# Rescheduling the hand-over from shared expert to routed experts: private sorted-row buffers, an earlier first chunk, shared-expert parts moved behind the chunk loop

A Trainium2 kernel in raw Bass, reviewed for correctness before it was run.

## The reference

~~~python
import numpy as np
import jax
import jax.numpy as jnp
def _softmax(x, axis=-1):
    return jax.nn.softmax(x, axis=axis)
def _gelu(x):
    return jax.nn.gelu(x, approximate=True)
def _silu(x):
    return jax.nn.silu(x)
def _sigmoid(x):
    return jax.nn.sigmoid(x)
def _layernorm(x, axis=-1, eps=1e-05):
    m = jnp.mean(x, axis=axis, keepdims=True)
    v = jnp.var(x, axis=axis, keepdims=True)
    return (x - m) / jnp.sqrt(v + eps)
def _scatter_add(tgt, idx, src, axis=0):
    return tgt.at[idx].add(src)
def _segment_sum(src, seg, n):
    return jax.ops.segment_sum(src, seg, n)
kernel_name = 'mk_xattn_ffn_d1_seqx_r4_cf50e4'
def setup_inputs(seed: int=0):
    np.random.seed(seed)
    _w = jnp.asarray
    def _rec_inputs():
        import jax
        import jax.numpy as jnp
        _rk = jax.random.key(seed)
        x = 7.22e-05 + 1 * jax.random.normal(jax.random.fold_in(_rk, 1), (2, 1024, 256), jnp.float32)
        _lenS = 1024 - jax.random.randint(jax.random.fold_in(_rk, 7), (2,), 0, max(1, 1024 // 4) + 1, jnp.int32)
        _lenS2 = 77 - jax.random.randint(jax.random.fold_in(_rk, 8), (2,), 0, max(1, 77 // 4) + 1, jnp.int32)
        _ctx_1024P = jax.random.normal(jax.random.fold_in(_rk, 11), (2, 16, 256), jnp.float32)
        _ctx_1024c = jax.random.dirichlet(jax.random.fold_in(_rk, 511), 0.3 * jnp.ones((16,), jnp.float32), (2, 77))
        _ctx_1024t = jnp.einsum('bsk,bkd->bsd', _ctx_1024c, _ctx_1024P)
        _ctx_1024t = _ctx_1024t * jax.lax.rsqrt(jnp.mean(jnp.square(_ctx_1024t)) + 1e-12) * 0.953939
        ctx_1024 = 4.13588e-05 + 0.999923 * (_ctx_1024t + 0.3 * jax.random.normal(jax.random.fold_in(_rk, 611), (2, 77, 256), jnp.float32))
        _validS = jnp.arange(1024)[None, :] < _lenS[:, None]
        _validS2 = jnp.arange(77)[None, :] < _lenS2[:, None]
        _causal = jnp.tril(jnp.ones((1024, 1024), dtype=bool))
        mask_1xSxS2_ff0 = jnp.where(jnp.ones((1, 1024, 77), dtype=bool), 0.0, -1000000000.0).astype(jnp.float32)
        return (x, ctx_1024, mask_1xSxS2_ff0)
    x, ctx_1024, mask_1xSxS2_ff0 = _rec_inputs()
    def _L0_xattn_setup():
        import jax, jax.numpy as jnp
        import numpy as np
        INP_SIZE = 256
        D_MODEL = 256
        B, S = (4, 512)
        key = jax.random.key(seed)
        ks = jax.random.split(key, 9)
        q = jax.random.normal(ks[0], (B, S, INP_SIZE), dtype=jnp.float32)
        k = jax.random.normal(ks[1], (B, S, INP_SIZE), dtype=jnp.float32)
        v = jax.random.normal(ks[2], (B, S, INP_SIZE), dtype=jnp.float32)
        mask = jnp.zeros((1, S, S), dtype=jnp.float32)
        kernel_q = jax.random.normal(ks[3], (INP_SIZE, D_MODEL), dtype=jnp.float32) * 0.05
        kernel_k = jax.random.normal(ks[4], (INP_SIZE, D_MODEL), dtype=jnp.float32) * 0.05
        kernel_v = jax.random.normal(ks[5], (INP_SIZE, D_MODEL), dtype=jnp.float32) * 0.05
        bias_q = jax.random.normal(ks[6], (D_MODEL,), dtype=jnp.float32) * 0.05
        bias_k = jax.random.normal(ks[7], (D_MODEL,), dtype=jnp.float32) * 0.05
        bias_v = jax.random.normal(ks[8], (D_MODEL,), dtype=jnp.float32) * 0.05
        return {'q': q, 'k': k, 'v': v, 'mask': mask, 'kernel_q': kernel_q, 'bias_q': bias_q, 'kernel_k': kernel_k, 'bias_k': bias_k, 'kernel_v': kernel_v, 'bias_v': bias_v}
    _L0_xattn_all = _L0_xattn_setup()
    _L0_xattn_in = {k: v for k, v in _L0_xattn_all.items() if k in ('kernel_q', 'bias_q', 'kernel_k', 'bias_k', 'kernel_v', 'bias_v')}
    del _L0_xattn_all
    def _L0_ffn_setup():
        import jax, jax.numpy as jnp
        import numpy as np
        H = 256
        I = 512
        E = 32
        B, S = (4, 512)
        def _grouped_mm(a, w, group_sizes):
            return jax.lax.ragged_dot(a, w, group_sizes)
        def _swiglu(x, gw, uw, dw):
            return jax.nn.silu(x @ gw) * (x @ uw) @ dw
        key = jax.random.key(seed)
        ks = jax.random.split(key, 8)
        scale = 0.02
        inp = {'hidden_states': jax.random.normal(ks[0], (B, S, H), dtype=jnp.float32), 'gate_w': jax.random.normal(ks[1], (H, E), dtype=jnp.float32) * scale, 'shared_gate_w': jax.random.normal(ks[2], (H, I), dtype=jnp.float32) * scale, 'shared_up_w': jax.random.normal(ks[3], (H, I), dtype=jnp.float32) * scale, 'shared_down_w': jax.random.normal(ks[4], (I, H), dtype=jnp.float32) * scale, 'routed_gate_w': jax.random.normal(ks[5], (E, H, I), dtype=jnp.float32) * scale, 'routed_up_w': jax.random.normal(ks[6], (E, H, I), dtype=jnp.float32) * scale, 'routed_down_w': jax.random.normal(ks[7], (E, I, H), dtype=jnp.float32) * scale}
        return inp
    _L0_ffn_all = _L0_ffn_setup()
    _L0_ffn_in = {k: v for k, v in _L0_ffn_all.items() if k in ('gate_w', 'shared_gate_w', 'shared_up_w', 'shared_down_w', 'routed_gate_w', 'routed_up_w', 'routed_down_w')}
    del _L0_ffn_all
    return {'x': x, 'ctx_1024': ctx_1024, 'mask_1xSxS2_ff0': mask_1xSxS2_ff0, 'L0_xattn_kernel_q': _L0_xattn_in['kernel_q'], 'L0_xattn_bias_q': _L0_xattn_in['bias_q'], 'L0_xattn_kernel_k': _L0_xattn_in['kernel_k'], 'L0_xattn_bias_k': _L0_xattn_in['bias_k'], 'L0_xattn_kernel_v': _L0_xattn_in['kernel_v'], 'L0_xattn_bias_v': _L0_xattn_in['bias_v'], 'L0_ffn_gate_w': _L0_ffn_in['gate_w'], 'L0_ffn_shared_gate_w': _L0_ffn_in['shared_gate_w'], 'L0_ffn_shared_up_w': _L0_ffn_in['shared_up_w'], 'L0_ffn_shared_down_w': _L0_ffn_in['shared_down_w'], 'L0_ffn_routed_gate_w': _L0_ffn_in['routed_gate_w'], 'L0_ffn_routed_up_w': _L0_ffn_in['routed_up_w'], 'L0_ffn_routed_down_w': _L0_ffn_in['routed_down_w']}
def reference(x, ctx_1024, mask_1xSxS2_ff0, L0_xattn_kernel_q, L0_xattn_bias_q, L0_xattn_kernel_k, L0_xattn_bias_k, L0_xattn_kernel_v, L0_xattn_bias_v, L0_ffn_gate_w, L0_ffn_shared_gate_w, L0_ffn_shared_up_w, L0_ffn_shared_down_w, L0_ffn_routed_gate_w, L0_ffn_routed_up_w, L0_ffn_routed_down_w):
    import jax
    import jax.numpy as jnp
    def _L0_xattn_ref(q, k, v, mask, kernel_q, bias_q, kernel_k, bias_k, kernel_v, bias_v):
        import jax, jax.numpy as jnp
        import numpy as np
        INP_SIZE = 256
        D_MODEL = 256
        B, S = (4, 512)
        qp = jnp.einsum('bsi,id->bsd', q, kernel_q) + bias_q
        kp = jnp.einsum('bsi,id->bsd', k, kernel_k) + bias_k
        vp = jnp.einsum('bsi,id->bsd', v, kernel_v) + bias_v
        dk = jnp.asarray(kp.shape[-1], dtype=jnp.float32)
        logits = jnp.einsum('bqd,bkd->bqk', qp, kp) / jnp.sqrt(dk)
        logits = logits + mask
        attn = jax.nn.softmax(logits, axis=-1)
        out = jnp.einsum('bqk,bkd->bqd', attn, vp)
        return out
    def _L0_ffn_ref(hidden_states, gate_w, shared_gate_w, shared_up_w, shared_down_w, routed_gate_w, routed_up_w, routed_down_w):
        import jax, jax.numpy as jnp
        import numpy as np
        H = 256
        I = 512
        E = 32
        B, S = (4, 512)
        def _grouped_mm(a, w, group_sizes):
            return jax.lax.ragged_dot(a, w, group_sizes)
        def _swiglu(x, gw, uw, dw):
            return jax.nn.silu(x @ gw) * (x @ uw) @ dw
        b, s, h = hidden_states.shape
        x = hidden_states.reshape(-1, h)
        shared_out = _swiglu(x, shared_gate_w, shared_up_w, shared_down_w)
        logits = x @ gate_w
        topk_ids = jnp.argmax(logits, axis=-1)
        topk_val = jnp.max(logits, axis=-1)
        scores = jax.nn.sigmoid(topk_val)[:, None]
        xs = x * scores
        tokens_per_expert = jnp.zeros((E,), jnp.int32).at[topk_ids].add(1)
        order = jnp.argsort(topk_ids)
        sorted_x = xs[order]
        g = _grouped_mm(sorted_x, routed_gate_w, tokens_per_expert)
        u = _grouped_mm(sorted_x, routed_up_w, tokens_per_expert)
        d = _grouped_mm(jax.nn.silu(g) * u, routed_down_w, tokens_per_expert)
        inv = jnp.argsort(order)
        routed_out = d[inv]
        return (shared_out + routed_out).reshape(b, s, h)
    x = x + _L0_xattn_ref(_layernorm(x, axis=-1), ctx_1024, ctx_1024, mask_1xSxS2_ff0, L0_xattn_kernel_q, L0_xattn_bias_q, L0_xattn_kernel_k, L0_xattn_bias_k, L0_xattn_kernel_v, L0_xattn_bias_v)
    x = x + _L0_ffn_ref(_layernorm(x, axis=-1), L0_ffn_gate_w, L0_ffn_shared_gate_w, L0_ffn_shared_up_w, L0_ffn_shared_down_w, L0_ffn_routed_gate_w, L0_ffn_routed_up_w, L0_ffn_routed_down_w)
    return x
_drawn_inputs = setup_inputs
def setup_inputs(seed=0):
    import zlib
    import numpy as np
    out = dict(_drawn_inputs(seed))
    spreads = {}
    factors = {'L0_xattn_bias_q': 8.0,
     'L0_xattn_bias_k': 64.0,
     'L0_ffn_gate_w': 6.051,
     'L0_ffn_routed_gate_w': 6.013,
     'L0_ffn_routed_up_w': 5.965,
     'L0_ffn_routed_down_w': 5.961,
     'L0_ffn_shared_gate_w': 8.0,
     'L0_ffn_shared_up_w': 8.0,
     'L0_ffn_shared_down_w': 8.0}
    for name, (base, spread) in spreads.items():
        noise = np.random.default_rng([zlib.crc32(name.encode()), seed]).standard_normal(out[name].shape)
        drawn = base * np.exp(spread * noise) if base else spread * noise
        out[name] = jnp.asarray(drawn.astype(out[name].dtype))
    for name, factor in factors.items():
        out[name] = (out[name] * factor).astype(out[name].dtype)
    return out
~~~

## The kernel before

This version passed the check below.

Parts that the change does not touch are left out, as marked.

~~~python
from contextlib import ExitStack
import concourse.bass as bass
from concourse import mybir
ALU = mybir.AluOpType
ACT = mybir.ActivationFunctionType
AX = mybir.AxisListType
F32 = mybir.dt.float32
BF16 = mybir.dt.bfloat16
I32 = mybir.dt.int32
U32 = mybir.dt.uint32
U16 = mybir.dt.uint16
P = 128
def build_cross_attention_moe(nc, x, ctx_in, mask, wq, bq, wk, bk, wv, bv, gate_w,
                              sh_gate_w, sh_up_w, sh_down_w, ex_gate_w, ex_up_w, ex_down_w, out):
    B, S, D = x.shape
    KV = ctx_in.shape[1]
    NE = gate_w.shape[1]
    FF = sh_gate_w.shape[1]
    T = B * S
    NT = T // P
    NTB = S // P
    NU = NT // 2
    KD = D // P
    KF = FF // P
    GT = 512
    QUADS = 4
    LW = P // QUADS
    MAX_CHUNKS = NE + (T - NE) // LW
    STORE = 16
    SLOTS = (MAX_CHUNKS + STORE - 1) // STORE * STORE
    HALVES = 2
    DH = D // HALVES
    HR = P // HALVES
    RING = 6
    ROUNDS = NE // RING
    REST = NE % RING
    SORTED_RING = 4
    EPS = 1e-5
    SCALE = float(D) ** -0.5
    LOG_LW = LW.bit_length() - 1
    assert D == 256 and KD == 2 and GT == 4 * P and REST > 0 and FF == 512
    assert SLOTS < P
    x_t = x.rearrange("b s d -> (b s) d").rearrange("(i p) d -> p i d", p=P)
    out_t = out.rearrange("b s d -> (b s) d").rearrange("(i p) d -> p i d", p=P)
    sorted_rows = nc.dram_tensor("sorted_rows", [T, D], F32, kind="Internal").ap()
    sorted_t = sorted_rows.rearrange("(i p) d -> p i d", p=P)
    slot_rows = nc.dram_tensor("slot_rows", [SLOTS * LW, D], F32, kind="Internal").ap()
    slot_c = slot_rows.rearrange("(c t) (a d) -> c a t d", t=LW, a=HALVES)
    with ExitStack() as st:
        def sb(name, shape, dt=F32):
            return st.enter_context(nc.sbuf_tensor(name, shape, dt))
        def sem(name):
            return st.enter_context(nc.semaphore(name))
        bank = [st.enter_context(nc.psum_tensor(f"bank{i}", [P, 512], F32)) for i in range(8)]
# ... lines 55 to 92 left out
        LATE_WORDS = SLOTS * DH
        late = sb("late", [P, LATE_WORDS])
        late_taken = [0]
        def until_routed(parts, *shape):
            n = 1
            for s_ in shape:
                n *= s_
            a = late_taken[0]
            late_taken[0] += n
            assert late_taken[0] <= LATE_WORDS
            return late[0:parts, a:a + n]
        y_halves = late[:, 0:SLOTS * DH].rearrange("p (c d) -> p c d", c=SLOTS)
        y_all = y_halves[0:HR]
        xnT_first = until_routed(P, 3, KD, GT).rearrange("p (g k t) -> p g k t", g=3, k=KD)
        pair_flat = until_routed(P, 2, 2, KD, P)
        pairT = pair_flat.rearrange("p (a b c d) -> p a b c d", a=2, b=2, c=KD)
        sorted_own = until_routed(P, 4, D).rearrange("p (a d) -> p a d", a=4)
        mask_flat = until_routed(P, B, NTB, KV)
        mask_b = mask_flat.rearrange("p (b i k) -> p b i k", b=B, i=NTB)
        never_early = late[0:HR, late_taken[0]:]
        x1 = sb("x1", [P, NT, D])
        xs_flat = sb("xs_flat", [P, KD * (T + LW)])
        xn = xs_flat[:, 0:NT * D].rearrange("p (i d) -> p i d", i=NT)
        xsT = xs_flat[:].rearrange("p (k t) -> p k t", k=KD)
        tot_first = pair_flat.rearrange("p (w e i) -> p w e i", w=2, e=NE)
        tot, first = tot_first[:, 0], tot_first[:, 1]
        probs = sb("probs", [P, 6, KV])
# ... lines 120 to 153 left out
        done_before = sb("done_before", [P, NE])
        begin_f = sb("begin_f", [P, 1])
        begin = sb("begin", [1, P], I32)
        turn = sb("turn", [1, NE + 1], U16)
        block_n = sb("block_n", [1, 1], I32)
        chunk_end = sb("chunk_end", [1, NE], I32)
        shg = sb("shg", [P, KD, FF])
        shu = sb("shu", [P, KD, FF])
        shd = sb("shd", [P, KF, D])
        ring_gu = sb("ring_gu", [P, RING, 2, KD, FF])
        ring_d = sb("ring_d", [P, RING, KF, D])
        taken[0] = 0
        g_silu = carve(P, P)
        h_r = carve(P, P)
        hT = carve(P, P)
        x_c = sb("x_c", [P, KD, LW])
        y_t = xn
        sorted_pair = [sorted_own[:, 0:2], sorted_own[:, 2:4]] + [
            pair_flat[:, 2 * D * b:2 * D * (b + 1)].rearrange("p (t d) -> p t d", t=2) for b in (0, 1)]
        x_in = [sem(f"x_in{g}") for g in range(4)]
        ctx_q_in = sem("ctx_q_in")
        k_bias_in = sem("k_bias_in")
        v_in = sem("v_in")
        mask_in = sem("mask_in")
        gate_in = sem("gate_in")
        shared_in = sem("shared_in")
        gu_in = [sem(f"gu_in{s}") for s in range(RING)]
        d_in = [sem(f"d_in{s}") for s in range(RING)]
        zeros_out = sem("zeros_out")
        scattered = sem("scattered")
        sorted_in = [sem(f"sorted_in{g}") for g in range(SORTED_RING)]
        y_stored = sem("y_stored")
        y_in = [sem(f"y_in{u}") for u in range(NU)]
        out_done = sem("out_done")
        pool_step = sem("pool_step")
        dve_step = sem("dve_step")
        consts = sem("consts")
        prep_pe = sem("prep_pe")
        prep_act = sem("prep_act")
        prep_dve = sem("prep_dve")
# ... lines 194 to 239 left out
        y_ready = sem("y_ready")
        sum_ready = sem("sum_ready")
        pool_waited = sem("pool_waited")
        PARTS = "p (t n) -> p t n"
        FLAT = "p a b -> p (a b)"
        FREE1 = 1
        FREE2 = 2
        EARLY_PARTS = {t: t - 7 for t in range(7, NU + 6)}
        LATE = len(EARLY_PARTS)
        def shared_banks(n):
            if n == 3 * KF:
                return bank[4], bank[5]
            return (bank[6], bank[7]) if n < 2 * KF or n % 2 else (bank[2], bank[3])
        def chunk_count(eng):
            return eng.value_load(chunk_end[0:1, NE - 1:NE], min_val=NE, max_val=MAX_CHUNKS)
        def block_count(eng):
            return eng.value_load(block_n[0:1, 0:1], min_val=(NE - 1) // STORE, max_val=(MAX_CHUNKS - 1) // STORE)
        block = st.enter_context(nc.Block())
        @block.sync
        def _(sp):
            def load_gate_up(e, s):
                sp.dma_start(ring_gu[:, s, 0], ex_gate_w[bass.ds(e, 1)].rearrange("a (p k) f -> p (a k) f", p=P)).then_inc(gu_in[s], 16)
                sp.dma_start(ring_gu[:, s, 1], ex_up_w[bass.ds(e, 1)].rearrange("a (p k) f -> p (a k) f", p=P)).then_inc(gu_in[s], 16)
            def load_down(e, s):
                sp.dma_start(ring_d[:, s], ex_down_w[bass.ds(e, 1)].rearrange("a (p m) d -> p (a m) d", p=P)).then_inc(d_in[s], 16)
            def load_rows(dst, src, done):
                sp.dma_start(dst, src.rearrange("(k p) d -> p k d", p=P)).then_inc(done, 16)
            def load_bias(dst, src, done):
                sp.dma_start(dst[:], src.rearrange("(a d) -> a d", a=1)).then_inc(done, 16)
            sp.dma_start(ctx_sb, ctx_in.rearrange("b k d -> k b d")).then_inc(ctx_q_in, 16)
            load_rows(wq_sb, wq, ctx_q_in)
            load_rows(wk_sb, wk, k_bias_in)
            load_bias(bk_row, bk, k_bias_in)
            load_bias(bq_row, bq, k_bias_in)
            sp.dma_start(x1[:, 0:4], x_t[:, 0:4]).then_inc(x_in[0], 16)
            load_rows(wv_sb, wv, v_in)
            load_bias(bv_row, bv, v_in)
            sp.dma_start(mask_sb, mask[0].rearrange("(i p) k -> p i k", p=P)).then_inc(mask_in, 16)
            for g in range(1, 4):
                sp.dma_start(x1[:, 4 * g:4 * g + 4], x_t[:, 4 * g:4 * g + 4]).then_inc(x_in[g], 16)
            sp.dma_start(gate_sb[:], gate_w.rearrange("(k p) e -> p k e", p=P)).then_inc(gate_in, 16)
            sp.dma_start(shg[:], sh_gate_w.rearrange("(k p) f -> p k f", p=P)).then_inc(shared_in, 16)
            sp.dma_start(shu[:], sh_up_w.rearrange("(k p) f -> p k f", p=P)).then_inc(shared_in, 16)
            sp.dma_start(shd[:], sh_down_w.rearrange("(m p) d -> p m d", p=P)).then_inc(shared_in, 16)
            for s in range(RING):
                load_gate_up(s, s)
                load_down(s, s)
            sp.wait_ge(consts, 9)
            sp.dma_start(slot_rows[NE * LW:].rearrange("(p r) d -> p r d", p=P),
                         zeros[:].to_broadcast([P, (SLOTS - NE) * LW // P, D])).then_inc(zeros_out, 16)
            sp.wait_ge(scattered, 16 * NT)
            sp.wait_ge(slot_ready, 2)
            for u in range(NU):
                b = u % SORTED_RING
                if u >= SORTED_RING:
                    sp.wait_ge(sortedT_done, u - SORTED_RING + 1)
                sp.dma_start(sorted_pair[b], sorted_t[:, 2 * u:2 * u + 2]).then_inc(sorted_in[b], 16)
            sp.wait_ge(table_ready, 3)
            def refill(e, s):
                end = sp.value_load(chunk_end[0:1, bass.ds(e, 1)], min_val=1, max_val=MAX_CHUNKS)
                sp.wait_ge(u_done, end + FREE1)
                load_gate_up(e + RING, s)
                sp.wait_ge(down_done, end)
                load_down(e + RING, s)
            with sp.Fori(0, ROUNDS - 1) as it:
                for s in range(RING):
                    refill(RING * it + s, s)
            for s in range(REST):
                refill(RING * (ROUNDS - 1) + s, s)
            for u in range(NU):
                sp.wait_ge(sum_ready, u + 1)
                sp.dma_start(out_t[:, 2 * u:2 * u + 2], x1[:, 2 * u:2 * u + 2]).then_inc(out_done, 16)
            sp.wait_ge(out_done, 16 * NU)
        @block.gpsimd
        def _(pool):
            steps = [0]
            def step(ins):
                steps[0] += 1
                ins.then_inc(pool_step, 1)
                pool.wait_ge(pool_step, steps[0])
            g_ = nc.gpsimd
            step(g_.memset(ident[:], 0.0))
            g_.affine_select(out=ident[:], in_=ident[:], compare_op=ALU.not_equal, fill=1.0, base=0,
                             pattern=[[-1, P]], channel_multiplier=1).then_inc(consts, 1)
            g_.memset(ones_row[:], 1.0).then_inc(consts, 1)
            g_.memset(power[:], -0.5).then_inc(consts, 1)
            g_.memset(zeros[:], 0.0).then_inc(consts, 1)
            pool.wait_ge(consts, 4)
            def rstd_1(g):
                a = 4 * g
                pool.wait_ge(ln1_stats, 4 * g + 4)
                step(g_.tensor_scalar(var1[:, a:a + 4], mv1[:, a:a + 4, 1], EPS, None, ALU.add))
                step(g_.tensor_tensor(rstd1[:, a:a + 4], var1[:, a:a + 4], power[:, 0:4], ALU.pow))
                step(g_.tensor_tensor(shift1[:, a:a + 4], mv1[:, a:a + 4, 0], rstd1[:, a:a + 4], ALU.mult))
                g_.tensor_scalar(shift1[:, a:a + 4], shift1[:, a:a + 4], -1.0, None, ALU.mult).then_inc(rstd1_ready, 1)
            rstd_1(0)
            rstd_1(1)
            g_.memset(ones_bf[:], 1.0).then_inc(consts, 1)
            step(g_.memset(before[:], 0.0))
            g_.affine_select(out=before[:], in_=before[:], compare_op=ALU.is_ge, fill=1.0, base=0,
                             pattern=[[-1, P]], channel_multiplier=1).then_inc(consts, 1)
            g_.iota(iota_row[:], pattern=[[1, P]], base=0, channel_multiplier=0,
                    allow_small_or_imprecise_dtypes=True).then_inc(consts, 1)
            g_.iota(iota_p[:], pattern=[[0, 1]], base=0, channel_multiplier=1,
                    allow_small_or_imprecise_dtypes=True).then_inc(consts, 1)
            g_.memset(ones_scan[:], 1.0).then_inc(consts, 1)
            rstd_1(2)
            rstd_1(3)
            def rstd_2(u):
                a = 2 * u
                pool.wait_ge(ln2_stats, 2 * u + 2)
                step(g_.tensor_scalar(var2[:, a:a + 2], mv2[:, a:a + 2, 1], EPS, None, ALU.add))
                g_.tensor_tensor(rstd2[:, a:a + 2], var2[:, a:a + 2], power[:, 0:2], ALU.pow).then_inc(rstd2_ready, 1)
            def scores(u):
                a = 2 * u
                pool.wait_ge(tanh_ready, u + 1)
                g_.tensor_scalar(score[:, a:a + 2], half_tanh[:, a:a + 2], 0.5, 0.5, ALU.mult, ALU.add).then_inc(score_ready, 1)
            for t in range(4, NU + 7):
                if 0 <= t - 4 < NU:
                    rstd_2(t - 4)
                if 0 <= t - 7 < NU:
                    scores(t - 7)
            pool.wait_ge(xs_ready, NT)
            pool.wait_ge(pos_ready, 1)
            for i in range(NT):
                g_.indirect_dma_start(
                    out=sorted_rows, out_offset=bass.IndirectOffsetOnAxis(ap=pos[:, i:i + 1], axis=0),
                    in_=xn[:, i, :], in_offset=None).then_inc(scattered, 16)
            pool.wait_ge(scattered, 16 * NT)
            g_.memset(xsT[:, :, T:T + LW], 0.0).then_inc(xsT_ready, 1)
            pool.wait_ge(table_ready, 3)
            g_.memset(never_early, 0.0)
            pool.wait_ge(begin_ready, 1)
            pool.wait_ge(xsT_ready, NU + 1)
            n_chunks = chunk_count(pool)
            blocks = block_count(pool)
            with pool.Fori(0, n_chunks) as c:
                col = pool.value_load(begin[0:1, bass.ds(c, 1)], min_val=0, max_val=T)
                pool.wait_ge(x0_used, c + FREE1)
                g_.tensor_copy(x_c[:, 0], xsT[:, 0, bass.ds(col, LW)]).then_inc(x0_part, 1)
                pool.wait_ge(u_done, c + FREE1)
                g_.tensor_copy(x_c[:, 1], xsT[:, 1, bass.ds(col, LW)]).then_inc(x1_part, 1)
            pool.wait_ge(y_stored, HALVES * 16 * (blocks + 1))
            pool.sem_inc(pool_waited, 1)
            for i in range(NT):
                g_.indirect_dma_start(
                    out=y_t[:, i, :], out_offset=None, in_=slot_rows,
                    in_offset=bass.IndirectOffsetOnAxis(ap=slot_i[:, i:i + 1], axis=0)).then_inc(y_in[i // 2], 16)
        @block.vector
        def _(dve):
            v = nc.vector
# ... lines 391 to 395 left out
            def layer_stats(u, stats, mv, done):
                a = 2 * u
                steps[0] += 1
                v.bn_stats(stats[:, a], x1[:, a]).then_inc(dve_step, 1)
                step(v.bn_stats(stats[:, a + 1], x1[:, a + 1]))
                for i in (a, a + 1):
                    v.bn_aggr(mv[:, i], stats[:, i]).then_inc(done, 1)
            def stage_mask(u):
# ... lines 404 to 408 left out
                step(v.tensor_tensor(probs[:, c:c + 2], bank[1][:, 0:2 * KV].rearrange(PARTS, t=2),
                                     mask_b[:, a // NTB, a % NTB:a % NTB + 2], ALU.add))
                v.tensor_reduce(nmax[:, a:a + 2], probs[:, c:c + 2], AX.X, ALU.max, negate=True).then_inc(scores_ready, 1)
            def stage_x1(u):
                a = 2 * u
# ... lines 414 to 417 left out
                for j in (0, 1):
                    v.scalar_tensor_tensor(out=x1[:, a + j], in0=bank[3][:, j * D:(j + 1) * D],
                                           scalar=rsum[:, a + j:a + j + 1], in1=x1[:, a + j],
                                           op0=ALU.mult, op1=ALU.add).then_inc(x1_ready, 1)
                dve.wait_ge(x1_ready, 2 * u + 2)
                layer_stats(u, stats2, mv2, ln2_stats)
# ... lines 424 to 430 left out
            def stage_top(u):
                a = 2 * u
                dve.wait_ge(gate_ready, u + 1)
                for j in (0, 1):
                    g = bank[5][:, j * NE:(j + 1) * NE]
                    step(v.max(top8[:, a + j], g))
                    v.max_index(idx8[:, a + j], top8[:, a + j], g).then_inc(top_ready, 1)
            def shared_h(n):
                h = h_s[:, n // KF % 2, n % KF]
                g, u = shared_banks(n)
                dve.wait_ge(sh_tanh, n + 1)
                step(v.scalar_tensor_tensor(out=h, in0=h, scalar=1.0, in1=g[:], op0=ALU.add, op1=ALU.mult))
                v.scalar_tensor_tensor(out=h, in0=h, scalar=0.5, in1=u[:], op0=ALU.mult, op1=ALU.mult).then_inc(sh_h, 1)
            def shared_residual(w):
                dve.wait_ge(sh_down, w + 1)
                rows = x1[:, 2 * w:2 * w + 2]
                v.tensor_tensor(rows, bank[4 + w % 2][:].rearrange(PARTS, t=2), rows, ALU.add).then_inc(residual_ready, 1)
            dve.wait_ge(prep_pe, 1)
            v.tensor_copy(ctxT.rearrange("p k n -> p (k n)"), bank[6][:, 0:KD * B * KV]).then_inc(prep_dve, 1)
# ... lines 450 to 459 left out
            for b in range(B):
                v.tensor_tensor(mask_b[:, b], mask_sb,
                                bias_k[:, b * KV:(b + 1) * KV].rearrange("p (a k) -> p a k", a=1).to_broadcast([P, NTB, KV]),
                                ALU.add).then_inc(prep_dve, 1)
            for u in (3, 4):
                dve.wait_ge(x_in[u // 2], 16)
# ... lines 466 to 482 left out
            dve.wait_ge(top_ready, NT)
            dve.wait_ge(consts, 9)
            step(v.tensor_copy(expert_f[:], idx8[:, :, 0]))
            v.tensor_tensor(onehot[:], iota_row[:, 0:NE].rearrange("p (a e) -> p a e", a=1).to_broadcast([P, NT, NE]),
# ... lines 487 to 505 left out
            steps[0] += 1
            v.tensor_tensor_scan(chunk_cum[:], ones_scan[:, 0:NE], chunk_f[:], 0.0, ALU.mult, ALU.add).then_inc(dve_step, 1)
            step(v.scalar_tensor_tensor(out=padding[:], in0=chunk_f[:], scalar=float(LW), in1=count_f[:],
                                        op0=ALU.mult, op1=ALU.subtract))
# ... lines 510 to 514 left out
            step(v.tensor_tensor(slot_f[:], slot_f[:], pos_f[:], ALU.add))
            v.tensor_copy(slot_i[:], slot_f[:]).then_inc(slot_ready, 1)
            step(v.tensor_scalar(done_before[:], chunk_cum[:], iota_p[:], None, ALU.is_le))
            step(v.tensor_tensor(done_before[:], done_before[:], padding[:], ALU.mult))
            step(v.tensor_reduce(begin_f[:], done_before[:], AX.X, ALU.add))
            v.scalar_tensor_tensor(out=begin_f[:], in0=iota_p[:], scalar=float(LW), in1=begin_f[:],
                                   op0=ALU.mult, op1=ALU.subtract).then_inc(slot_ready, 1)
            step(v.tensor_scalar(block_n[:], chunk_cum[0:1, NE - 1:NE], -1.0, None, ALU.add))
            step(v.tensor_scalar(block_n[:], block_n[:], STORE.bit_length() - 1, None, ALU.arith_shift_right))
            v.tensor_copy(chunk_end[:], chunk_cum[0:1]).then_inc(table_ready, 1)
            v.memset(turn[:, 0:1], 1).then_inc(table_ready, 1)
            v.tensor_scalar(turn[:, 1:NE + 1], chunk_cum[0:1], 1.0, None, ALU.add).then_inc(table_ready, 1)
            shared_residual(0)
            shared_residual(1)
            for n in range(LATE, 3 * KF):
                shared_h(n)
            for w in range(2, NU - 2):
                shared_residual(w)
            dve.wait_ge(begin_done, 1)
            v.tensor_scalar(begin[:], bank[1][0:1, 0:P], float(T), None, ALU.min).then_inc(begin_ready, 1)
            def gated(c):
                dve.wait_ge(silu_done, c + 1 + FREE1)
                dve.wait_ge(u_done, c + 1 + FREE1)
                dve.wait_ge(hT_ready, c + FREE1)
                rows = "p (f m) -> p m f"
                v.tensor_tensor(h_r.rearrange("p (m f) -> p m f", m=KF), g_silu.rearrange(rows, m=KF),
                                bank[1][:, 0:P].rearrange(rows, m=KF), ALU.mult).then_inc(h_ready, 1)
            def turn_h(c):
                dve.wait_ge(h_ready, c + 1 + FREE1)
                v.transpose(hT, h_r).then_inc(hT_ready, 1)
            def sum_y(c):
                dve.wait_ge(y_taken, c + 1 + FREE2)
                sums = y_all[:, bass.ds(c, 1)].rearrange("p c d -> p (c d)")
                other = y_halves[HR:P, bass.ds(c, 1)].rearrange("p c d -> p (c d)")
                v.tensor_tensor(sums, other, sums, ALU.add).then_inc(y_ready, 1)
            n_chunks = chunk_count(dve)
            shared_h(3 * KF)
            gated(0)
            turn_h(0)
            gated(1)
            dve.wait_ge(down_done, 1)
            turn_h(1)
            with dve.Fori(2, n_chunks) as c:
                gated(c)
                dve.wait_ge(down_done, c)
                turn_h(c)
                sum_y(c - 2)
            sum_y(n_chunks - 2)
            sum_y(n_chunks - 1)
            for n in range(3 * KF + 1, 4 * KF):
                shared_h(n)
            for u in range(NU):
                if u >= NU - 2:
                    shared_residual(u)
                    dve.wait_ge(residual_ready, u + 1)
                dve.wait_ge(y_in[u], 32)
                v.tensor_tensor(x1[:, 2 * u:2 * u + 2], x1[:, 2 * u:2 * u + 2], y_t[:, 2 * u:2 * u + 2], ALU.add).then_inc(sum_ready, 1)
        @block.scalar
        def _(act):
            a_ = nc.scalar
            act.wait_ge(prep_pe, 2)
            a_.copy(wqT.rearrange("p k n -> p (k n)"), bank[7][:]).then_inc(prep_act, 1)
            act.wait_ge(prep_pe, 3)
            a_.copy(bq_wide.rearrange("p k n -> p (k n)"), bank[4][:, 0:KD * P]).then_inc(prep_act, 1)
            def normalise(u):
                act.wait_ge(rstd1_ready, u // 2 + 1)
                for i in (0, 1):
                    n = 2 * u + i
                    a_.activation(xn[:, n], x1[:, n], ACT.Identity, bias=shift1[:, n:n + 1],
                                  scale=rstd1[:, n:n + 1]).then_inc(xn_ready, 1)
            def keep_normT(u):
                act.wait_ge(normT_done, u + 1)
                if u >= 2:
                    act.wait_ge(logits_ready, u - 1)
                a_.copy(pairT[:, u % 2].rearrange("p j k c -> p (j k c)"), bank[0][:]).then_inc(pairT_ready, 1)
            def exponentials(u):
                act.wait_ge(scores_ready, u + 1)
# ... lines 592 to 595 left out
            def keep_probsT(u):
                act.wait_ge(probsT_done, u + 1)
                if u >= 2:
                    act.wait_ge(av_ready, u - 1)
                a_.copy(pT[:, u % 2].rearrange("p j c -> p (j c)"), bank[2][0:KV, 0:2 * P]).then_inc(pT_ready, 1)
            def keep_norm2T(u):
                act.wait_ge(norm2T_done, u + 1)
# ... lines 603 to 611 left out
            act.wait_ge(prep_pe, 6)
            a_.mul(qk[:].rearrange("p k n -> p (k n)"), bank[2][:, 0:KD * B * KV], SCALE).then_inc(prep_act, 1)
            def scaled(u):
                act.wait_ge(score_ready, u + 1)
                act.wait_ge(norm2T_done, u + 1)
                for n in (2 * u, 2 * u + 1):
                    a_.activation(xn[:, n], xn[:, n], ACT.Copy, scale=score[:, n:n + 1]).then_inc(xs_ready, 1)
            def shared_tanh(n):
                act.wait_ge(sh_gu, n + 1)
                if n % KF == 0 and n >= 2 * KF:
                    act.wait_ge(sh_down, 2 * (n // KF - 2) + 2)
                a_.activation(h_s[:, n // KF % 2, n % KF], shared_banks(n)[0][:], ACT.Tanh, scale=0.5).then_inc(sh_tanh, 1)
            for t in range(2, NU + 8):
                if 0 <= t - 3 < NU:
# ... lines 626 to 634 left out
                if t == 3:
                    act.wait_ge(prep_pe, 7)
                    a_.copy(v_sb[:].rearrange("p k n -> p (k n)"), bank[3][0:KV, 0:B * D]).then_inc(prep_act, 1)
                if 0 <= t - 8 < NU:
                    scaled(t - 8)
                if 0 <= t - 7 < NU:
                    top_tanh(t - 7)
                if t in EARLY_PARTS:
                    shared_tanh(EARLY_PARTS[t])
            for n in range(LATE, 3 * KF):
                shared_tanh(n)
            act.wait_ge(xsT_ready, 1)
            for u in range(NU):
                act.wait_ge(sortedT_done, u + 1)
                a_.copy(xsT[:, :, 2 * P * u:2 * P * (u + 1)].rearrange("p k (j c) -> p j k c", j=2),
                        bank[6 + u % 2][:].rearrange("p (j k c) -> p j k c", j=2, k=KD)).then_inc(xsT_ready, 1)
            def silu(c):
                act.wait_ge(g_done, c + 1)
                act.wait_ge(h_ready, c + FREE1)
                a_.activation(g_silu, bank[0][:, 0:P], ACT.Silu).then_inc(silu_done, 1)
            def take_y(c):
                act.wait_ge(down_done, c + 1)
                a_.copy(y_halves[:, bass.ds(c, 1)].rearrange("p c d -> p (c d)"), bank[2][:, 0:DH]).then_inc(y_taken, 1)
            def store_y(b, a):
                act.dma_start(slot_c[bass.ds(STORE * b, STORE), a].rearrange("c t d -> t c d"),
                              y_all[a * LW:(a + 1) * LW, bass.ds(STORE * b, STORE)]).then_inc(y_stored, 16)
            act.wait_ge(table_ready, 3)
            n_chunks = chunk_count(act)
            blocks = block_count(act)
            shared_tanh(3 * KF)
            act.wait_ge(zeros_out, 16)
            for j in range(STORE):
                silu(j)
                if j:
                    take_y(j - 1)
            with act.Fori(1, blocks) as b:
                for j in range(STORE):
                    silu(STORE * b + j)
                    take_y(STORE * b + j - 1)
                    if j == 3:
                        act.wait_ge(y_ready, STORE * b)
                    if j in (3, 8):
                        store_y(b - 1, j // 8)
            with act.Fori(STORE * blocks, n_chunks) as c:
                silu(c)
                take_y(c - 1)
            take_y(n_chunks - 1)
            act.wait_ge(y_ready, STORE * blocks)
            for a in range(HALVES):
                store_y(blocks - 1, a)
            act.wait_ge(y_ready, n_chunks)
            for a in range(HALVES):
                store_y(blocks, a)
            for n in range(3 * KF + 1, 4 * KF):
                shared_tanh(n)
        @block.tensor
        def _(pe):
            te = nc.tensor
            for credit in (y_taken, y_taken, silu_done, h_ready, hT_ready, x0_used, u_done):
                pe.sem_inc(credit, FREE1)
            pe.wait_ge(consts, 3)
            pe.wait_ge(ctx_q_in, 16 * 2)
            for k in range(KD):
                for b in range(B):
                    c = (k * B + b) * KV
                    ins = te.transpose(bank[6][:, c:c + KV], ctx_sb[:, b, k * P:(k + 1) * P], ident[0:KV, 0:KV])
            ins.then_inc(prep_pe, 1)
            for dk in range(KD):
# ... lines 703 to 794 left out
            pe.wait_ge(prep_dve, 4)
            def shared_up(n):
                g, m = n // KF, n % KF
                if 1 <= n < 2 * KF:
# ... lines 799 to 806 left out
                ins.then_inc(sh_gu, 1)
            def shared_down(w):
                pe.wait_ge(sh_h, KF * (w // 2 + 1))
                if w >= 2:
                    pe.wait_ge(residual_ready, w - 1)
                for j in (0, 1):
                    c = (2 * (w % 2) + j) * P
# ... lines 814 to 817 left out
            for t in range(2, NU + 7):
# ... lines 819 to 838 left out
                if t in EARLY_PARTS:
                    shared_up(EARLY_PARTS[t])
            pe.wait_ge(onehot_ready, 1)
            pe.wait_ge(consts, 9)
            te.matmul(bank[0][:], before[:], onehot[:].rearrange("p i e -> p (i e)"), start=True, stop=True)
            te.matmul(bank[1][:], ones_bf[:], onehot[:].rearrange("p i e -> p (i e)"), start=True, stop=True).then_inc(ranks_ready, 1)
            shared_down(0)
            shared_down(1)
            for n in range(LATE, 3 * KF):
                shared_up(n)
            shared_down(2)
            shared_down(3)
            shared_down(4)
            def sorted_transposes(u):
                b = u % SORTED_RING
                pe.wait_ge(sorted_in[b], 16 * (u // SORTED_RING + 1))
                if u >= 2:
                    pe.wait_ge(xsT_ready, u)
                transpose_parts(bank[6 + u % 2], sorted_pair[b].rearrange("p j (c k) -> p j k c", k=KD), sortedT_done)
            for u in range(SORTED_RING):
                sorted_transposes(u)
            shared_down(5)
            pe.wait_ge(slot_ready, 2)
            te.matmul(bank[1][0:1, 0:P], begin_f[:], ident[:], start=True, stop=True).then_inc(begin_done, 1)
            for u in range(SORTED_RING, NU):
                sorted_transposes(u)
            pe.wait_ge(residual_ready, NU - 2)
            shared_up(3 * KF)
            def gate_up(w, s):
                def part(g, k):
                    for q in range(QUADS):
                        ins = te.matmul(bank[g][q * LW:(q + 1) * LW, 0:P], x_c[:, k],
                                        ring_gu[:, s, g, k, q * P:(q + 1) * P], start=(k == 0), stop=(k == KD - 1))
                    return ins
                pe.wait_ge(x0_part, w)
                pe.wait_ge(silu_done, w)
                part(0, 0)
                pe.wait_ge(x1_part, w)
                part(0, 1).then_inc(g_done, 1)
                pe.wait_ge(h_ready, w)
                part(1, 0).then_inc(x0_used, 1)
                part(1, 1).then_inc(u_done, 1)
            def down_of(w, s):
                pe.wait_ge(hT_ready, w)
                pe.wait_ge(y_taken, w)
                for m in range(HALVES):
                    for half in range(HALVES):
                        for a in range(HALVES):
                            r = half * HR + a * LW
                            f = HALVES * half + m
                            ins = te.matmul(bank[2][r:r + LW, 0:DH], hT[:, f * LW:(f + 1) * LW],
                                            ring_d[:, s, f, a * DH:(a + 1) * DH],
                                            start=(m == 0), stop=(m == HALVES - 1))
                ins.then_inc(down_done, 1)
            n_chunks = chunk_count(pe)
            def turn_of(e):
                return nc.values_load(turn[0:1, bass.ds(e, 1)], engines=(mybir.EngineType.PE,), min_val=1, max_val=MAX_CHUNKS + 1,
                                      skip_runtime_bounds_check_because="unsigned, a running sum of chunks with at least one for each expert")
            def other_chunks(w, end, s, landed):
                pe.wait_ge(d_in[s], landed)
                with pe.If(w + 1 < end):
                    with pe.Fori(w + 1, end) as more:
                        gate_up(more, s)
                        down_of(more, s)
# ... lines 903 to 924 left out
                    other_chunks(w, end, s, 16 * it + 16)
                    w, end = next_expert(end, RING * it + s, s, 16 * it + (16 if s + 1 < RING else 32))
                carry(w, end)
            w, end = carried()
            for s in range(REST):
                other_chunks(w, end, s, 16 * ROUNDS + 16)
                if s + 1 < REST:
                    w, end = next_expert(end, RING * ROUNDS + s, s, 16 * ROUNDS + 16)
            down_of(n_chunks + 1, REST - 1)
            shared_up(3 * KF + 1)
            pe.wait_ge(y_taken, n_chunks + FREE2)
            shared_up(3 * KF + 2)
            shared_up(3 * KF + 3)
            shared_down(6)
            shared_down(7)
    return nc
_INS = ["x", "ctx_1024", "mask_1xSxS2_ff0", "L0_xattn_kernel_q", "L0_xattn_bias_q", "L0_xattn_kernel_k",
        "L0_xattn_bias_k", "L0_xattn_kernel_v", "L0_xattn_bias_v", "L0_ffn_gate_w",
        "L0_ffn_shared_gate_w", "L0_ffn_shared_up_w", "L0_ffn_shared_down_w",
        "L0_ffn_routed_gate_w", "L0_ffn_routed_up_w", "L0_ffn_routed_down_w"]
def kernel(**inputs):
    import numpy as _np
    import concourse.bacc as _bacc
    from concourse import mybir as _mybir
    from concourse.bass_utils import run_bass_kernel_spmd as _run
    nc = _bacc.Bacc("TRN2", target_bir_lowering=False, num_devices=1)
    arrays, args = {}, []
    for name in _INS:
        a = _np.ascontiguousarray(inputs[name])
        arrays[f"in_{name}_dram"] = a
        args.append(nc.dram_tensor(f"in_{name}_dram", a.shape, _mybir.dt.from_np(a.dtype), kind="ExternalInput").ap())
    shape = inputs["x"].shape
    args.append(nc.dram_tensor("out_0_dram", shape, _mybir.dt.float32, kind="ExternalOutput").ap())
# ... lines 958 to 961 left out
~~~

## The change

The change shortens the stretch between routing and the first routed chunk. Each pair of sorted token tiles gets its own SBUF buffer and semaphore, so all eight loads go out without waiting for transposes, and Pool gathers chunk 0 as soon as the first 256 sorted columns are in place. The start-table matmul moves earlier, and a dummy Silu loads the activation table ahead of the loop. The last two thirds-group down projections and all of token group 3 move behind the chunk loop, so the loop's small buffers now sit in the second half of the shared hidden buffer.

~~~diff
--- before.py
+++ after.py
@@ -33,9 +33,8 @@
     HR = P // HALVES
     RING = 6
     ROUNDS = NE // RING
     REST = NE % RING
-    SORTED_RING = 4
     EPS = 1e-5
     SCALE = float(D) ** -0.5
     LOG_LW = LW.bit_length() - 1
     assert D == 256 and KD == 2 and GT == 4 * P and REST > 0 and FF == 512
@@ -105,9 +104,9 @@
         y_all = y_halves[0:HR]
         xnT_first = until_routed(P, 3, KD, GT).rearrange("p (g k t) -> p g k t", g=3, k=KD)
         pair_flat = until_routed(P, 2, 2, KD, P)
         pairT = pair_flat.rearrange("p (a b c d) -> p a b c d", a=2, b=2, c=KD)
-        sorted_own = until_routed(P, 4, D).rearrange("p (a d) -> p a d", a=4)
+        sorted_own = until_routed(P, NT, D).rearrange("p (a d) -> p a d", a=NT)
         mask_flat = until_routed(P, B, NTB, KV)
         mask_b = mask_flat.rearrange("p (b i k) -> p b i k", b=B, i=NTB)
         never_early = late[0:HR, late_taken[0]:]
         x1 = sb("x1", [P, NT, D])
@@ -161,16 +160,15 @@
         shu = sb("shu", [P, KD, FF])
         shd = sb("shd", [P, KF, D])
         ring_gu = sb("ring_gu", [P, RING, 2, KD, FF])
         ring_d = sb("ring_d", [P, RING, KF, D])
-        taken[0] = 0
+        taken[0] = KF * GT
         g_silu = carve(P, P)
         h_r = carve(P, P)
         hT = carve(P, P)
+        warm = sb("warm", [1, 1])
         x_c = sb("x_c", [P, KD, LW])
         y_t = xn
-        sorted_pair = [sorted_own[:, 0:2], sorted_own[:, 2:4]] + [
-            pair_flat[:, 2 * D * b:2 * D * (b + 1)].rearrange("p (t d) -> p t d", t=2) for b in (0, 1)]
         x_in = [sem(f"x_in{g}") for g in range(4)]
         ctx_q_in = sem("ctx_q_in")
         k_bias_in = sem("k_bias_in")
         v_in = sem("v_in")
@@ -180,9 +178,9 @@
         gu_in = [sem(f"gu_in{s}") for s in range(RING)]
         d_in = [sem(f"d_in{s}") for s in range(RING)]
         zeros_out = sem("zeros_out")
         scattered = sem("scattered")
-        sorted_in = [sem(f"sorted_in{g}") for g in range(SORTED_RING)]
+        sorted_in = [sem(f"sorted_in{u}") for u in range(NU)]
         y_stored = sem("y_stored")
         y_in = [sem(f"y_in{u}") for u in range(NU)]
         out_done = sem("out_done")
         pool_step = sem("pool_step")
@@ -245,11 +243,10 @@
         FREE1 = 1
         FREE2 = 2
         EARLY_PARTS = {t: t - 7 for t in range(7, NU + 6)}
         LATE = len(EARLY_PARTS)
+        DOWNS_FIRST = 4
         def shared_banks(n):
-            if n == 3 * KF:
-                return bank[4], bank[5]
             return (bank[6], bank[7]) if n < 2 * KF or n % 2 else (bank[2], bank[3])
         def chunk_count(eng):
             return eng.value_load(chunk_end[0:1, NE - 1:NE], min_val=NE, max_val=MAX_CHUNKS)
         def block_count(eng):
@@ -287,14 +284,10 @@
             sp.wait_ge(consts, 9)
             sp.dma_start(slot_rows[NE * LW:].rearrange("(p r) d -> p r d", p=P),
                          zeros[:].to_broadcast([P, (SLOTS - NE) * LW // P, D])).then_inc(zeros_out, 16)
             sp.wait_ge(scattered, 16 * NT)
-            sp.wait_ge(slot_ready, 2)
             for u in range(NU):
-                b = u % SORTED_RING
-                if u >= SORTED_RING:
-                    sp.wait_ge(sortedT_done, u - SORTED_RING + 1)
-                sp.dma_start(sorted_pair[b], sorted_t[:, 2 * u:2 * u + 2]).then_inc(sorted_in[b], 16)
+                sp.dma_start(sorted_own[:, 2 * u:2 * u + 2], sorted_t[:, 2 * u:2 * u + 2]).then_inc(sorted_in[u], 16)
             sp.wait_ge(table_ready, 3)
             def refill(e, s):
                 end = sp.value_load(chunk_end[0:1, bass.ds(e, 1)], min_val=1, max_val=MAX_CHUNKS)
                 sp.wait_ge(u_done, end + FREE1)
@@ -369,17 +362,21 @@
             g_.memset(xsT[:, :, T:T + LW], 0.0).then_inc(xsT_ready, 1)
             pool.wait_ge(table_ready, 3)
             g_.memset(never_early, 0.0)
             pool.wait_ge(begin_ready, 1)
-            pool.wait_ge(xsT_ready, NU + 1)
             n_chunks = chunk_count(pool)
             blocks = block_count(pool)
-            with pool.Fori(0, n_chunks) as c:
+            def take_x(c, col):
+                pool.wait_ge(x0_used, c + FREE1)
+                g_.tensor_copy(x_c[:, 0], xsT[:, 0, col]).then_inc(x0_part, 1)
+                pool.wait_ge(u_done, c + FREE1)
+                g_.tensor_copy(x_c[:, 1], xsT[:, 1, col]).then_inc(x1_part, 1)
+            pool.wait_ge(xsT_ready, 2)
+            take_x(0, slice(0, LW))
+            pool.wait_ge(xsT_ready, NU + 1)
+            with pool.Fori(1, n_chunks) as c:
                 col = pool.value_load(begin[0:1, bass.ds(c, 1)], min_val=0, max_val=T)
-                pool.wait_ge(x0_used, c + FREE1)
-                g_.tensor_copy(x_c[:, 0], xsT[:, 0, bass.ds(col, LW)]).then_inc(x0_part, 1)
-                pool.wait_ge(u_done, c + FREE1)
-                g_.tensor_copy(x_c[:, 1], xsT[:, 1, bass.ds(col, LW)]).then_inc(x1_part, 1)
+                take_x(c, bass.ds(col, LW))
             pool.wait_ge(y_stored, HALVES * 16 * (blocks + 1))
             pool.sem_inc(pool_waited, 1)
             for i in range(NT):
                 g_.indirect_dma_start(
@@ -527,12 +524,12 @@
             shared_residual(0)
             shared_residual(1)
             for n in range(LATE, 3 * KF):
                 shared_h(n)
-            for w in range(2, NU - 2):
-                shared_residual(w)
             dve.wait_ge(begin_done, 1)
             v.tensor_scalar(begin[:], bank[1][0:1, 0:P], float(T), None, ALU.min).then_inc(begin_ready, 1)
+            for w in range(2, DOWNS_FIRST):
+                shared_residual(w)
             def gated(c):
                 dve.wait_ge(silu_done, c + 1 + FREE1)
                 dve.wait_ge(u_done, c + 1 + FREE1)
                 dve.wait_ge(hT_ready, c + FREE1)
@@ -547,9 +544,8 @@
                 sums = y_all[:, bass.ds(c, 1)].rearrange("p c d -> p (c d)")
                 other = y_halves[HR:P, bass.ds(c, 1)].rearrange("p c d -> p (c d)")
                 v.tensor_tensor(sums, other, sums, ALU.add).then_inc(y_ready, 1)
             n_chunks = chunk_count(dve)
-            shared_h(3 * KF)
             gated(0)
             turn_h(0)
             gated(1)
             dve.wait_ge(down_done, 1)
@@ -560,16 +556,30 @@
                 turn_h(c)
                 sum_y(c - 2)
             sum_y(n_chunks - 2)
             sum_y(n_chunks - 1)
-            for n in range(3 * KF + 1, 4 * KF):
-                shared_h(n)
-            for u in range(NU):
-                if u >= NU - 2:
-                    shared_residual(u)
+            def sum_tokens(u):
+                if u >= DOWNS_FIRST:
                     dve.wait_ge(residual_ready, u + 1)
                 dve.wait_ge(y_in[u], 32)
-                v.tensor_tensor(x1[:, 2 * u:2 * u + 2], x1[:, 2 * u:2 * u + 2], y_t[:, 2 * u:2 * u + 2], ALU.add).then_inc(sum_ready, 1)
+                rows = x1[:, 2 * u:2 * u + 2]
+                v.tensor_tensor(rows, rows, y_t[:, 2 * u:2 * u + 2], ALU.add).then_inc(sum_ready, 1)
+            for w in range(DOWNS_FIRST, NU - 2):
+                shared_residual(w)
+            last = 3 * KF
+            shared_h(last)
+            sum_tokens(0)
+            shared_h(last + 1)
+            sum_tokens(1)
+            shared_h(last + 2)
+            sum_tokens(2)
+            sum_tokens(3)
+            shared_h(last + 3)
+            sum_tokens(4)
+            sum_tokens(5)
+            for w in range(NU - 2, NU):
+                shared_residual(w)
+                sum_tokens(w)
         @block.scalar
         def _(act):
             a_ = nc.scalar
             act.wait_ge(prep_pe, 2)
@@ -642,8 +652,13 @@
                 if t in EARLY_PARTS:
                     shared_tanh(EARLY_PARTS[t])
             for n in range(LATE, 3 * KF):
                 shared_tanh(n)
+            act.wait_ge(table_ready, 3)
+            n_chunks = chunk_count(act)
+            blocks = block_count(act)
+            act.wait_ge(consts, 1)
+            a_.activation(warm[:], ident[0:1, 0:1], ACT.Silu)
             act.wait_ge(xsT_ready, 1)
             for u in range(NU):
                 act.wait_ge(sortedT_done, u + 1)
                 a_.copy(xsT[:, :, 2 * P * u:2 * P * (u + 1)].rearrange("p k (j c) -> p j k c", j=2),
@@ -657,12 +672,8 @@
                 a_.copy(y_halves[:, bass.ds(c, 1)].rearrange("p c d -> p (c d)"), bank[2][:, 0:DH]).then_inc(y_taken, 1)
             def store_y(b, a):
                 act.dma_start(slot_c[bass.ds(STORE * b, STORE), a].rearrange("c t d -> t c d"),
                               y_all[a * LW:(a + 1) * LW, bass.ds(STORE * b, STORE)]).then_inc(y_stored, 16)
-            act.wait_ge(table_ready, 3)
-            n_chunks = chunk_count(act)
-            blocks = block_count(act)
-            shared_tanh(3 * KF)
             act.wait_ge(zeros_out, 16)
             for j in range(STORE):
                 silu(j)
                 if j:
@@ -684,9 +695,9 @@
                 store_y(blocks - 1, a)
             act.wait_ge(y_ready, n_chunks)
             for a in range(HALVES):
                 store_y(blocks, a)
-            for n in range(3 * KF + 1, 4 * KF):
+            for n in range(3 * KF, 4 * KF):
                 shared_tanh(n)
         @block.tensor
         def _(pe):
             te = nc.tensor
@@ -845,26 +856,22 @@
             shared_down(0)
             shared_down(1)
             for n in range(LATE, 3 * KF):
                 shared_up(n)
+            pe.wait_ge(slot_ready, 2)
+            te.matmul(bank[1][0:1, 0:P], begin_f[:], ident[:], start=True, stop=True).then_inc(begin_done, 1)
             shared_down(2)
             shared_down(3)
-            shared_down(4)
+            pe.wait_ge(table_ready, 3)
+            n_chunks = chunk_count(pe)
             def sorted_transposes(u):
-                b = u % SORTED_RING
-                pe.wait_ge(sorted_in[b], 16 * (u // SORTED_RING + 1))
+                pe.wait_ge(sorted_in[u], 16)
                 if u >= 2:
                     pe.wait_ge(xsT_ready, u)
-                transpose_parts(bank[6 + u % 2], sorted_pair[b].rearrange("p j (c k) -> p j k c", k=KD), sortedT_done)
-            for u in range(SORTED_RING):
+                transpose_parts(bank[6 + u % 2], sorted_own[:, 2 * u:2 * u + 2].rearrange("p j (c k) -> p j k c", k=KD),
+                                sortedT_done)
+            for u in range(NU):
                 sorted_transposes(u)
-            shared_down(5)
-            pe.wait_ge(slot_ready, 2)
-            te.matmul(bank[1][0:1, 0:P], begin_f[:], ident[:], start=True, stop=True).then_inc(begin_done, 1)
-            for u in range(SORTED_RING, NU):
-                sorted_transposes(u)
-            pe.wait_ge(residual_ready, NU - 2)
-            shared_up(3 * KF)
             def gate_up(w, s):
                 def part(g, k):
                     for q in range(QUADS):
                         ins = te.matmul(bank[g][q * LW:(q + 1) * LW, 0:P], x_c[:, k],
@@ -889,9 +896,8 @@
                             ins = te.matmul(bank[2][r:r + LW, 0:DH], hT[:, f * LW:(f + 1) * LW],
                                             ring_d[:, s, f, a * DH:(a + 1) * DH],
                                             start=(m == 0), stop=(m == HALVES - 1))
                 ins.then_inc(down_done, 1)
-            n_chunks = chunk_count(pe)
             def turn_of(e):
                 return nc.values_load(turn[0:1, bass.ds(e, 1)], engines=(mybir.EngineType.PE,), min_val=1, max_val=MAX_CHUNKS + 1,
                                       skip_runtime_bounds_check_because="unsigned, a running sum of chunks with at least one for each expert")
             def other_chunks(w, end, s, landed):
@@ -930,12 +936,13 @@
                 other_chunks(w, end, s, 16 * ROUNDS + 16)
                 if s + 1 < REST:
                     w, end = next_expert(end, RING * ROUNDS + s, s, 16 * ROUNDS + 16)
             down_of(n_chunks + 1, REST - 1)
-            shared_up(3 * KF + 1)
+            for w in range(DOWNS_FIRST, NU - 2):
+                shared_down(w)
             pe.wait_ge(y_taken, n_chunks + FREE2)
-            shared_up(3 * KF + 2)
-            shared_up(3 * KF + 3)
+            for n in range(3 * KF, 4 * KF):
+                shared_up(n)
             shared_down(6)
             shared_down(7)
     return nc
 _INS = ["x", "ctx_1024", "mask_1xSxS2_ff0", "L0_xattn_kernel_q", "L0_xattn_bias_q", "L0_xattn_kernel_k",
~~~

## The check

The check is the build for the chip, then a run in the instruction-level simulator with its race detector on. The run must end, and the outputs must be finite and agree with the reference within bounds. The ways it can end:

A. it passes
B. a data race: two accesses to the same memory (SBUF, PSUM or DRAM) that nothing orders, a PSUM bank conflict among them
C. a semaphore race: a wait that different increments can meet, or an increment or clear that is not ordered with a wait and can change what the wait sees
D. deadlock or hang: instructions wait on each other for ever, whether the build finds the cycle, the simulator stops, or the run times out
E. NaN or inf turns up in an output or on the way
F. wrong values: finite, but they differ from the reference by more than the check allows
G. a read of memory that was never written or still holds another tile's data, or an access out of bounds
H. the build refuses the kernel: no space, an operand or instruction that the hardware rules do not allow, or a check of the builder such as low-precision accumulation
I. the chip stops the program with an error

## The review, before the run

**PSUM banks 6 and 7 at the start of the sorted transposes (least trusted).** `LATE` is 7, so parts n = 7..11 run late. `shared_banks(11)` gives `(bank[6], bank[7])`. ACT reads bank 6 in `shared_tanh(11)`. DVE reads banks 6 and 7 in `shared_h(11)`. Then `sorted_transposes(0)` and `(1)` write the same two banks from PE.

In the old order PE ran `shared_down(4)` first. Its `pe.wait_ge(sh_h, KF * (w // 2 + 1))` is `sh_h >= 12`, so `shared_h(11)` had finished. The new code moves `shared_down(4)` behind the chunk loop. These PE waits remain after `shared_up(11)` was issued:
- `slot_ready >= 2` and `table_ready >= 3`. DVE raises both before it begins `shared_h(7)`.
- `shared_down(2)` and `(3)`: `sh_h >= 8`, and `residual_ready >= 1` and `>= 2`. DVE runs residuals 0 and 1 before `shared_h(7)`.
- `sorted_in[0] >= 16`. Its chain is SP, `scattered`, then Pool's waits on `xs_ready` and `pos_ready`. None of these contains a late shared part.
- `if u >= 2: pe.wait_ge(xsT_ready, u)`, which does not apply to u = 0 or 1.

The reuse wait of `shared_up(11)` lies in omitted lines. It can cover at most earlier parts (n = 9 for this pair of banks), never part 11 itself. `begin_ready` does follow `shared_h(11)` on DVE, but only Pool waits on it, and PE sees that only through `x0_part`, after all the transposes.

So nothing orders PE's write of bank 6 after the reads by `shared_tanh(11)` and `shared_h(11)`, nor its write of bank 7 after the DVE read. The scatter and reload probably take longer than the five late parts, so the values may well come out right in one run. A detector that goes by ordering still sees the conflict. The Trainium skill's "PSUM — Partial Sum Buffer" page also says bank sharing must be guarded by a semaphore.

**Checked and found safe.**
- Late region: 3072 + 1024 + 4096 + 1232 = 9424 words, within 12288. `never_early` starts at 9424 and still covers the remainder.
- `sorted_own` becomes y chunks 32..63. ACT writes y only after all eight `sortedT_done` waits.
- Dropping SP's `slot_ready` wait is fine, because the loads no longer touch `pair_flat`, which `tot`/`first` alias.
- `sorted_in[u]` receives exactly one increment of 16, against a wait for 16.
- Chunk 0: every expert owns at least one chunk, so `done_before` is 0 and `begin[0]` is 0. `slice(0, LW)` matches. `xsT_ready >= 2` means the memset plus the copy of columns 0..255.
- `taken[0] = KF * GT`, assuming `h_s` starts at the carve base: the loop buffers fall in `h_s[:, 1]`. `shared_down(3)` finishes reading it before `g_done` lets `silu(0)` write. Group 2 in `h_s[:, 0]` survives the loop. Group 3 rewrites `h_s[:, 1]` only after `y_taken >= n_chunks + FREE2`.
- Bank 1: the begin matmul follows `slot_ready >= 2`. `gate_up` overwrites it only after `begin_ready` has passed through Pool and `x0_part`.
- Banks 4 and 5: downs 4 and 5 wait for residual counts 3 and 4, which DVE reaches before the loop.
- Part 12 now uses banks 2 and 3, after all y have been taken.
- Tail: `sum_tokens(0..3)` gets its ordering because `shared_residual(5)` waits on `sh_down >= 6`, and PE waited `residual_ready >= 4` before that. Later ones wait explicitly. The y gathers do not depend on the parts that follow them, so no cycle appears.
- `warm`: `consts >= 1` is met by the `ident` select, the first of Pool's in-order increments. The tile is never read.
- Register loads on PE and ACT follow `table_ready >= 3`.
- Arithmetic is unchanged apart from order in time.

Chances: A 0.12, B 0.78, C 0.02, D 0.03, E 0.01, F 0.01, G 0.01, H 0.02, I 0.00

Forecast: B.

## The result

The version failed with a data race.

~~~text
PsumBankConflict: PSUM bank conflict (core 0): PE WRITE(bank6) and the earlier DVE READ(bank6) both use PSUM bank 6, partitions 0-31, and nothing orders them: the earlier instruction is DVE instruction #213 and engine PE is only synchronized with DVE instructions through #210. Two engines may not access one 2048-byte PSUM bank within the same 32-partition quadrant at the same time, reads included and whether or not their bytes overlap (here partitions 0-127 on DVE and 0-127 on PE): the bank is one single-ported RAM per partition and the hardware does not arbitrate. On trn2 the NEFF runs to completion and NRT reports TRAINIUM_NC_ERROR_TYPE_PSUM_COLLISION (NRT_EXEC_COMPLETED_WITH_ERR, code 1004), a colliding read can return corrupted data and a colliding Activation or DVE write is mostly dropped; measured for every pairing of a PE write, an Activation read or write and a DVE read or write in one block, clean across quadrants and across banks. Order the two with a semaphore wait, or put them on different banks. (neuron-cc's scheduler fences such pairs, in a pass concourse does not run; Tile serializes the accesses to each PSUM bank.)
Prior Instruction I-988 : DVE TensorScalarPtr wait:S[sh_tanh]>=12 out=[dt.float32@h_place_set+1536:[[4096, 128], [1, 512]]] in=[dt.float32@h_place_set+1536:[[4096, 128], [1, 512]], 1, dt.float32@bank6_set:[[512, 128], [1, 512]]] op0=AluOpType.add reverse0=False op1=AluOpType.mult reverse1=False apply_transpose=False is_tensor_scalar_addr=False is_scalar_tensor_tensor=True is_tensor_tensor_scan=False negate_second_output=False  update:S[dve_step]++1
Current Instruction I-2332 :  PE Matmult wait:S[sorted_in0]>=16 out=[dt.float32@bank6_set:[[512, 128], [1, 128]]] in=[dt.float32@ident_set:[[128, 128], [1, 128]], dt.float32@late_set+4096:[[12288, 128], [2, 128]]] start_tensor_calc=True stop_tensor_calc=True is_transpose=True tile_size=(128, 128) tile_position=(0, 0) 
~~~

## The repair

A later version passed the same check. Against the failing version:

~~~diff
--- before.py
+++ after.py
@@ -857,18 +857,19 @@
             shared_down(1)
             for n in range(LATE, 3 * KF):
                 shared_up(n)
             pe.wait_ge(slot_ready, 2)
             te.matmul(bank[1][0:1, 0:P], begin_f[:], ident[:], start=True, stop=True).then_inc(begin_done, 1)
             shared_down(2)
             shared_down(3)
             pe.wait_ge(table_ready, 3)
             n_chunks = chunk_count(pe)
+            pe.wait_ge(sh_h, 3 * KF)
             def sorted_transposes(u):
                 pe.wait_ge(sorted_in[u], 16)
                 if u >= 2:
                     pe.wait_ge(xsT_ready, u)
                 transpose_parts(bank[6 + u % 2], sorted_own[:, 2 * u:2 * u + 2].rearrange("p j (c k) -> p j k c", k=KD),
                                 sortedT_done)
             for u in range(NU):
                 sorted_transposes(u)
             def gate_up(w, s):
~~~

## Why

**The fault.** PSUM banks 6 and 7 lost the waits that kept the sorted transposes behind the last late shared part.

The tool names two instructions, and both can be identified from their operands.

- The earlier one waits for `sh_tanh` >= 12 and writes `h_place_set+1536`. In `shared_h(n)` the wait is `n + 1`, so n = 11. The offset 1536 is 3 × 512, the place of `h_s[:, 0, 3]`, as 11 // 4 % 2 = 0 and 11 % 4 = 3. It is the first `scalar_tensor_tensor`, with `in1=g[:]`. Part 11 is odd, so `shared_banks` gives `bank[6], bank[7]` and `g` is bank 6.
- The later one waits for `sorted_in0` >= 16, writes the first 128 columns of bank 6 and reads `late_set+4096`. `sorted_own` starts at 3072 + 1024 = 4096, so this is the first transpose of `sorted_transposes(0)`.

Before the change, PE ran `shared_down(4)` between `shared_up(11)` and the first sorted transpose. Its `pe.wait_ge(sh_h, KF * (w // 2 + 1))` is `sh_h` >= 12. That count is reached only by the second instruction of `shared_h(11)`, and so the wait covered both reads. It stood there for the data of `h_s`, but it also protected the banks. The other printed wait of `shared_down(4)`, `residual_ready` >= 3, did so too, because DVE ran `shared_residual(2)` after `shared_h(11)`.

The change moves `shared_down(4)` and `(5)` behind the chunk loop. In the printed lines PE then meets only these waits between issuing part 11 and the first sorted transpose:
- `slot_ready` >= 2 and `table_ready` >= 3, which DVE raises before `shared_h(7)`;
- `sh_h` >= 8 and `residual_ready` >= 1 and >= 2, in `shared_down(2)` and `(3)`;
- `sorted_in[0]` >= 16, whose chain through SP and Pool includes no late part.

None follows `shared_h(11)`. The message says that PE is synchronized with DVE "through #210" while the read is #213. If only the two vector instructions of each part are numbered, #210 is the end of `shared_h(9)`, which fits a bank-reuse wait inside `shared_up(11)`. Those lines are left out, so this is an inference.

**The repair.** One line does it: `pe.wait_ge(sh_h, 3 * KF)` before the transposes, that is `sh_h` >= 12. Each of parts 0 to 11 adds one, in DVE order, so PE passes only after part 11 has read bank 6 and bank 7. ACT's read of bank 6 in `shared_tanh(11)` is covered too, since DVE waits for `sh_tanh` >= 12 first.

The wait adds no cycle. PE has already issued `shared_up(11)`, and also `shared_down(0)` and `(1)`, which `shared_tanh(8)` needs through `sh_down` >= 2. The repair holds no unrelated line. It restores a real order and the version passed, so it cures the fault.

**Not settled.** The run stopped at one pair. By the printed lines, the ACT read of bank 6 and the second DVE read, of bank 7 against `sorted_transposes(1)`, were unordered as well, but no run reports them. Nor does the evidence show whether the accesses would ever overlap in time.

## On a chip

The hazard is real on a chip: the Trainium skill's page "PSUM — Partial Sum Buffer" states that a TensorE write meeting a VectorE read in the same bank and 32-partition quadrant is not arbitrated, ends with status 1004 and mostly gives the reader wrong data. Harm needs the two to coincide, or PE to overwrite bank 6 before the read; whether the scatter and reload in between would always take longer than the late shared parts is not shown.

## The review in hindsight

The review was right in letter, place and mechanism. The deciding step was to ask what else the moved `shared_down(4)` had been waiting for: "The new code moves `shared_down(4)` behind the chunk loop." It then listed the printed waits left to PE before the first transposes and asked of them whether any could follow the last late part.

It also limited what the omitted lines could do: the reuse wait of `shared_up(11)` "can cover at most earlier parts (n = 9 for this pair of banks), never part 11 itself". A wait placed before part 11 is issued cannot stand for part 11's own reads. The tool's "through #210" fits that.

One statement had no support: "The scatter and reload probably take longer than the five late parts" is a guess at timing, since no durations are printed. It was marked as probable and the forecast did not rest on it. The entries on the safe list were not contradicted: the repaired version keeps that code and passed.

## What to carry to other kernels

When a block of work is moved to a later place, list every wait inside it and ask which other buffers or banks relied on that wait, beyond the data it was written for. For each PSUM bank whose next writer now comes earlier in program order, look for a wait on the writing engine that cannot be met before the last access by each other engine has completed. A wait that the writing engine passed before it issued the work those readers consume cannot serve. As the Trainium skill's page "PSUM — Partial Sum Buffer" says, guard by bank and quadrant, reads included.
